# A change to a kernel

A Trainium2 kernel in raw Bass for eight cores. Each change is traced through the code before it is run; then its result is given, and at the end why.

## The inputs

The reference program's inputs, by name, type and shape, before any split over the cores:

~~~text
x: float32 [16, 512, 64, 64]
L0_conv_K_w: float32 [49, 512]
L0_conv_K_b: float32 [49]
L0_conv_conv0_w: float32 [512, 512]
L0_conv_conv0_b: float32 [512]
L0_conv_ln_w: float32 [512, 7, 7]
L0_conv_ln_b: float32 [512, 7, 7]
L0_conv_conv1_w: float32 [512, 512]
L0_conv_conv1_b: float32 [512]
L1_conv_weights1: float32 [64, 64, 64, 64]
L1_conv_weights2: float32 [64, 64, 64, 64]
~~~

## The kernel

This version passes the check below. Parts that the changes do not touch are left out, as marked.

~~~python
import numpy as np
from contextlib import ExitStack
import concourse.bass as bass
from concourse import mybir
from concourse.alu_op_type import AluOpType as ALU
F32 = mybir.dt.float32
ACT = mybir.ActivationFunctionType
AX = mybir.AxisListType
P = 128
CORES = 8
B, C, H, W = 16, 512, 64, 64
HW = H * W
K = 7
TAPS = K * K
PAD = K // 2
T = C // P
GN_EPS = 1e-5
LN_EPS = 1e-5
GN_CH = 16
IMGS, OWN = 4, 2
FCH = 64
REST = C - 2 * FCH
# ... lines 23 to 73 stand in the diff
BLOCK_DONE = [1 + max(ORDER.index(FIRST[_b] + _i) for _i in range(BLOCK_STEPS)) for _b in range(IMGS)]
PE_AT = {0: ["mean"], 1: ["var"], 2: ["rims"], 3: ["logit_bias", "logits0"], 4: ["logits1", "logits2"],
# ... lines 76 to 102 left out
HALFK = H // 2 + 1
SGRP = FCH // GN_CH
RI = 2
SPEC = W * RI
KH = W // 2
KPAIRS = (HALFK + 1) // 2
BO = IMGS * FCH
HRB = 2 * RI * IMGS
WRING = 5
MIX_TAIL = 3
# ... lines 113 to 220 stand in the diff
            return ctx.enter_context(nc.semaphore(name))
        self.wts, self.y_blk = wts, y_blk
        self.weights = [shared[:, 0], shared[:, 1]]
        self.img = shared[:, 2:2 + IMGS // 2].rearrange("p b (c w) -> p b c w", w=W)
        self.w_in = [sem(f"w_in{i}") for i in range(WRING)]
        self.img_in = [sem("img_in0"), sem("img_in1")]
        self.pair_in = [sem("pair_in0"), sem("pair_in1")]
    def load_weights(self, eng, kx):
# ... lines 229 to 239 stand in the diff
        def sem(name):
            return ctx.enter_context(nc.semaphore(name))
# ... lines 242 to 253 left out
        ident = sb("ident", [P, P])
        group_avg = sb("group_avg", [P, P])
        all_avg = sb("all_avg", [P, P])
# ... lines 257 to 265 stand in the diff
        dev = sb("dev", [P, T])
        var = sb("var", [P, T])
# ... lines 268 to 274 stand in the diff
        esum = sb("esum", [P, 1])
        rsum = sb("rsum", [P, 1])
        taps_n = sb("taps_n", [P, C])
        fil = sb("fil", [P, T, TAPS])
        fil0 = sb("fil0", [P, T, TAPS])
        fstat = sb("fstat", [P, 6])
# ... lines 281 to 288 stand in the diff
        eturn_ps = bank("eturn_ps")
# ... lines 290 to 308 stand in the diff
        act_root = sem("act_root")
        act_exp = sem("act_exp")
        act_eturn = sem("act_eturn")
        s_stat = sem("s_stat")
        s_dev = sem("s_dev")
        s_var = sem("s_var")
        s_kws = sem("s_kws")
        s_mean_sel = sem("s_mean_sel")
# ... lines 317 to 326 left out
        s_bias_sel = sem("s_bias_sel")
        s_band = sem("s_band")
# ... lines 329 to 336 stand in the diff
        block = ctx.enter_context(nc.Block())
        def schedule(ahead, step, pieces, table):
            done = -1
            for s, n in enumerate(SLOT_STEP):
                done = done if n is None else n
                if ahead:
                    name, count, stage = ahead
                    last = next((i for i, k in enumerate(ORDER) if READY[STEPS[k][0]] > s), NSTEP) - 1
# ... lines 345 to 347 left out
        def _(sp):
            def image(b, j):
# ... lines 350 to 352 left out
                for t in range(T):
                    sp.dma_start(xt[:, t, :].rearrange("p (h n) -> p h n", h=2)[:, :, NB * j:NB * (j + 1)],
                                 cols[t, :, :, NB * j:NB * (j + 1)]).then_inc(x_in[j], 16)
            def turned(b, n):
                n += UNITS // XU * b
                if n >= 2:
                    sp.wait_ge(pe_step["taps"], XU // 2 * (n - 1))
                unit = XU * n % UNITS
                sp.dma_start(x_t[:, n % 2], x_turned[b, :, unit:unit + XU]).then_inc(turned_in[n % 2], 16)
            def next_image(b, j):
                if b + 1 < IMGS:
# ... lines 364 to 386 stand in the diff
            for i in range(2):
                pieces[f"weights{i}"] = lambda b, i=i: in_last(b, lambda: spectral.load_weights(sp, i))
# ... lines 389 to 392 left out
            def step(n, work):
                for piece, b in work:
                    piece(b)
# ... lines 396 to 401 stand in the diff
                        sp.dma_start(dst[:], src).then_inc(consts_in, 16)
                image(0, j)
            for dst, src in dense_loads:
                sp.dma_start(dst[:], src).then_inc(dense_in, 16)
# ... lines 406 to 409 left out
        def _(pool):
            nc.gpsimd.memset(conv.xs[:], 0.0).then_inc(conv.xs_clear, 1)
            nc.gpsimd.memset(bandw[:], 0.0).then_inc(bandw_clear, 1)
# ... lines 413 to 443 left out
        def _(dve):
            v = nc.vector
            steps = [0]
            def done(ins):
                ins.then_inc(dve_step, 1)
                steps[0] += 1
            def settle():
                dve.wait_ge(dve_step, steps[0])
            def stats_of(b, j):
# ... lines 453 to 459 left out
                dve.sem_inc(passed, 1)
# ... lines 461 to 463 left out
                dve.sem_inc(s_stat, 1)
            def group_mean(b):
                dve.wait_ge(pe_step["mean"], b + 1)
                mean = means[:, b % 2]
                done(v.tensor_copy(mean, mean_ps))
                settle()
# ... lines 470 to 490 stand in the diff
                done(v.reciprocal(rstd, root[:]))
# ... lines 492 to 577 left out
            def conv1(b):
                dve.wait_ge(pe_step["conv1"], b + 1)
# ... lines 580 to 584 left out
                settle()
# ... lines 586 to 597 stand in the diff
                settle()
                done(v.tensor_scalar(fsum[:], fsum[:], -1.0, None, ALU.mult))
                settle()
# ... lines 601 to 611 stand in the diff
                pieces[f"logits{i}"] = lambda b, i=i: logits(b, i)
# ... lines 613 to 622 left out
        def _(pe):
            mm = nc.tensor.matmul
            pe.wait_ge(consts_in, NCONST)
            def mean_(b):
                pe.wait_ge(s_stat, b + 1)
                mm(mean_ps, group_avg[:], mv[:, :, 0], start=True, stop=True).then_inc(pe_step["mean"], 1)
            def var_(b):
# ... lines 630 to 640 stand in the diff
                    for t in range(T):
                        ins = mm(zb_ps[TK * h:TK * h + TK], kws[:, t, :], means[:, b % 2, t:t + 1], start=t == 0, stop=t == T - 1)
                ins.then_inc(pe_step["zbias"], 1)
            def logits(b, i):
                if 4 * b + i >= 2:
                    pe.wait_ge(s_z, 4 * b + i - 1)
                for t in range(T):
                    for h in range(2):
                        ins = mm(turn_ps[i % 2][TK * h:TK * h + TK, :], kws[:, t, :],
# ... lines 650 to 723 left out
def forward(nc, conv, spectral, spec, consts):
    with ExitStack() as ctx:
        def sb(name, shape):
            return ctx.enter_context(nc.sbuf_tensor(name, shape, F32))
        def sem(name):
            return ctx.enter_context(nc.semaphore(name))
        img, img_in = spectral.img, spectral.img_in
# ... lines 731 to 734 left out
        fw = sb("fw", [P, SPEC])
        st = sb("st", [P, SGRP, 2, 6])
        mv = sb("mv1", [P, SGRP, 2])
        mean = sb("mean1", [P, SGRP])
        dev = sb("dev1", [P, SGRP])
# ... lines 740 to 743 left out
        h_ps = [ctx.enter_context(nc.psum_tensor(f"h_ps{i}", [P, NB], F32)) for i in range(2)]
        w_ps = [ctx.enter_context(nc.psum_tensor(f"w_ps{i}", [P, NB], F32)) for i in range(2)]
        s_ps = ctx.enter_context(nc.psum_tensor("s_ps", [P, NB], F32))
        consts_in = sem("f_consts_in")
        s_stat, s_dev, s_var, s_root, s_norm = (sem("f_" + n) for n in ("stat", "dev", "var", "root", "norm"))
# ... lines 749 to 758 left out
        NW = HALFK // 3
# ... lines 760 to 763 left out
        def _(sp):
            for dst, src in ((half_avg, consts["half_avg"]), (fh, consts["fh"]), (fw, consts["fw"])):
                sp.dma_start(dst[:], src).then_inc(consts_in, 16)
            spectral.load_weights(sp, 2)
            def steps(*place):
# ... lines 769 to 774 stand in the diff
                for place in ("pair", "mean", "var"):
                    steps(place, b)
                for i in range(NH):
                    steps("rows", b, i)
# ... lines 779 to 784 left out
                steps("after", b)
# ... lines 786 to 794 left out
        def _(dve):
            v = nc.vector
            steps = [0]
            def done(ins):
                ins.then_inc(dve_step, 1)
                steps[0] += 1
            def settle():
                dve.wait_ge(dve_step, steps[0])
            def shifts(*place):
                for n in steps_at(*place):
                    conv.upto("shift", n + SHIFT_AHEAD, lambda m: conv.shift(dve, m))
# ... lines 806 to 817 stand in the diff
                    done(v.bn_aggr(mv[:, g, :], st[:, g].rearrange("p i s -> p (i s)")))
                settle()
                dve.sem_inc(s_stat, 1)
# ... lines 821 to 831 left out
                if b:
                    dve.wait_ge(s_norm, b * SGRP)
# ... lines 834 to 841 left out
                settle()
# ... lines 843 to 849 stand in the diff
                for i in range(NH):
# ... lines 851 to 855 left out
        def _(act):
# ... lines 857 to 864 left out
                steps("pair", b)
                steps("mean", b)
# ... lines 867 to 874 left out
                    steps("rows", b, i)
# ... lines 876 to 884 left out
                steps("after", b)
# ... lines 886 to 900 left out
                steps("pair", b)
                mean_(b)
                steps("mean", b)
# ... lines 904 to 914 left out
                    steps("rows", b, i)
# ... lines 916 to 924 left out
                steps("after", b)
def mix(nc, conv, spectral, spec, cols, consts):
    with ExitStack() as ctx:
        def sb(name, shape):
            return ctx.enter_context(nc.sbuf_tensor(name, shape, F32))
        def sem(name):
            return ctx.enter_context(nc.semaphore(name))
# ... lines 932 to 940 left out
        ident = sb("ident1", [P, P])
        m_ps = [ctx.enter_context(nc.psum_tensor(f"m_ps{i}", [P, NB], F32)) for i in range(2)]
        u_ps = [ctx.enter_context(nc.psum_tensor(f"u_ps{i}", [P, NB], F32)) for i in range(2)]
        t_ps = ctx.enter_context(nc.psum_tensor("t_ps", [P, NB], F32))
# ... lines 945 to 976 left out
        def _(sp):
# ... lines 978 to 985 left out
            def store(p):
                sp.wait_ge(c_copied, p + 1)
                rows = zt[:, p % 2, 0:BO * nk(p)].rearrange("p (k x) -> p k x", x=BO)
                sp.dma_start(cols[:, 2 * p:2 * p + nk(p), :], rows[0:W]).then_inc(z_out[p % 2], 16)
                if im_rows(p):
                    row, first, count = im_rows(p)
                    sp.dma_start(cols[:, row:row + count, :], rows[W:2 * W, first:first + count]).then_inc(z_out[p % 2], 16)
            sp.dma_start(gw[:], consts["gw"]).then_inc(consts_in, 16)
            sp.dma_start(ident[:], consts["ident"]).then_inc(consts_in, 16)
            def steps(numbers):
# ... lines 996 to 1001 stand in the diff
            for p in range(KPAIRS + 1):
# ... lines 1003 to 1010 left out
            conv.wait_stores(sp, NSTEP)
# ... lines 1012 to 1097 left out
        def _(pe):
            mm = nc.tensor.matmul
            pe.wait_ge(consts_in, 32)
            def products(kx):
                pe.wait_ge(w_in[kx % WRING], 16 * (kx // WRING + 1))
                pe.wait_ge(laid, 2 * (kx + 1))
                if kx >= 2:
                    pe.wait_ge(y_copied, kx - 1)
                for m8 in range(KH // 4):
                    for s in range(2):
                        for q in range(4):
                            m = 4 * m8 + q
                            ins = mm(m_ps[kx % 2][QP * q:QP * (q + 1), FCH * m8:FCH * (m8 + 1)], xr[:, kx % 2, m, :],
                                     wk[kx % WRING][:, s, m], start=s == 0, stop=s == 1)
                ins.then_inc(mixed, 1)
# ... lines 1113 to 1137 left out
            for p in range(KPAIRS + 1):
# ... lines 1139 to 1154 left out
                for n in steps[1:]:
# ... lines 1156 to 1162 stand in the diff
            return ctx.enter_context(nc.sbuf_tensor(name, shape, F32))
        def sem(name):
            return ctx.enter_context(nc.semaphore(name))
        PAIRS = IMGS // 2
        PARTS = 4
        COLS = W // 2 // PARTS
        zb = sb("zb", [P, 2, W // 2, P])
        gh = sb("gh", [P, P])
        ps = [ctx.enter_context(nc.psum_tensor(f"d_ps{i}", [P, NB], F32)) for i in range(4)]
# ... lines 1172 to 1188 left out
        def _(pe):
            pe.wait_ge(consts_in, 16)
            for b in range(PAIRS):
                for i in range(ND):
# ... lines 1193 to 1195 left out
                    for j in range(4):
                        ins = nc.tensor.matmul(ps[i % 4][:, P * j:P * (j + 1)], zb[:, b, 4 * i + j, :], gh[:], start=True, stop=True)
                    ins.then_inc(d_done, 1)
        @block.vector
# ... lines 1200 to 1210 stand in the diff
            for b in range(PAIRS):
                act.wait_ge(added, b * ND + ND)
                act.dma_start(pair_rows(out_blk, b), xb[b]).then_inc(out_stored, 16)
            act.wait_ge(out_stored, 16 * PAIRS)
def layer0_constants():
# ... lines 1216 to 1218 left out
    peer = (i[:, None] == (i[None] + TK) % P).astype(f)
    fold = np.zeros((P, TAPS), f)
# ... lines 1221 to 1233 stand in the diff
    turn = (n[:, None] * n[None]) % H
    cos, sin = np.cos(2 * np.pi * turn / H), np.sin(2 * np.pi * turn / H)
    cos[turn == H // 4] = cos[turn == 3 * H // 4] = 0
    sin[turn == H // 2] = 0
    row = (n % EROWS) * EROWS + n // EROWS
    fh = np.zeros((2, H, RI, 2, HALFK))
# ... lines 1240 to 1246 stand in the diff
    rows = np.zeros((H, H))
    rows[:HALFK] = 2 * cos[:HALFK]
    rows[0] /= 2
    rows[HALFK - 1] /= 2
# ... lines 1251 to 1257 stand in the diff
            "gw": gw.reshape(P, P).astype(f), "gh": gh.reshape(P, P).astype(f)}
# ... lines 1259 to 1273 stand in the diff
        backward(nc, spectral.weights[-IMGS // 2:], spectral.pair_in, cols, out_blk, consts)
def channel_order(h):
    first, last, rest = np.arange(FCH), np.arange(C - FCH, C), np.arange(FCH, C - FCH)
    parts = [a.reshape(T, -1) for a in ((first, last)[h], (last, first)[h], rest)]
# ... lines 1278 to 1282 left out
def layer0_layouts(order, K_w, K_b, c0_w, c0_b, ln_w, ln_b, c1_w, c1_b):
# ... lines 1284 to 1291 left out
    return {"kw_t": rows(kw_t), "k_b": k_b.reshape(P, 1), "c0_t": rows(c0_w[order][:, order].T), "c1_t": rows(c1_w[order][:, order].T),
            "c0_b": rows(c0_b[order])[:, :, 0], "c1_b": rows(c1_b[order])[:, :, 0],
            "ln_w": rows(taps(ln_w.reshape(C, TAPS)[order])), "ln_b": rows(taps(ln_b.reshape(C, TAPS)[order]))}
# ... lines 1295 to 1309 stand in the diff
def kernel(x, L0_conv_K_w, L0_conv_K_b, L0_conv_conv0_w, L0_conv_conv0_b, L0_conv_ln_w, L0_conv_ln_b,
# ... lines 1311 to 1318 left out
    shared = [{**layer0_layouts(orders[h], *params), **fixed,
               "wts": weight_rows(np.asarray((L1_conv_weights1, L1_conv_weights2)[h]))} for h in range(2)]
    in_maps = []
    for core in range(CORES):
# ... lines 1323 to 1326 left out
                  "x_steps": step_images(mine[:, quad_order(orders[h])])}
        in_maps.append({f"in_{n}": np.ascontiguousarray(a) for n, a in arrays.items()})
# ... lines 1329 to 1345 stand in the diff
                out[b, channels[2 * FCH:]] = rest[i]
    return out
~~~

## The check

Each version is built for the chip and then run in the instruction-level simulator with its race detector on. The run must end, and the outputs must be finite and agree with the reference within bounds. A version can fail by a data race, a semaphore race, a deadlock, NaN or inf, wrong values, a read of memory that it has not written, or a refusal by the build. The simulator fills memory that was never written with NaN and refuses most reads of bytes that still belong to an earlier tile. The race detector takes semaphore waits and drains, with what follows from them, as order. Queue order serves between TensorE's matmuls and transposes, except in the row-tile case below; on another engine it does not order a compute instruction's write after an earlier compute instruction's read, whatever the distance. It also counts as data races, when nothing orders them, two engines on one PSUM bank and 32-partition quadrant, reads included; two matmuls from different row tiles of one tiling mode into one bank and quadrant; and two Pool instructions in which different Q7 cores both read or both write the same 16 partitions, the cores being counted from each operand's start partition. A wait on an engine's compute instruction covers its earlier compute instructions. Most reads of SBUF or PSUM bytes last written under another tensor's name are refused, padding included.

## Change 1, to the kernel above

~~~diff
--- before.py
+++ after.py
@@ -23,51 +23,64 @@
 EROWS = 8
 KBLK = H // EROWS + 1
 WP = W + 2 * PAD
-ERUN = KBLK * WP
+JW = 2
+WB, WO = WP // JW, W // JW
+ERUN = KBLK * WB
 COPIES = 4
-JQ = 2
+JT = COPIES * JW
 QP = P // COPIES
-QCH = P // (COPIES * EROWS)
-QUADS = P // (QCH * EROWS)
-SLOTS = QCH * QUADS
+PCH = QP // (JW * EROWS)
+QUADS = P // QP
+HALVES = 2
+PAIRQ = QUADS * HALVES
+SLOTS = PCH * PAIRQ
 BAND = 3 * EROWS - 1
-QROW = COPIES * QCH * BAND * JQ
-WIN = 2 * EROWS * JQ
+PROW = JT * PCH * BAND * JW
+WIN = 2 * EROWS * JW
 BLOCK_STEPS, REST_STEPS = FCH // SLOTS, REST // SLOTS
+GSTEPS = BLOCK_STEPS
+GPAIRS = GSTEPS * PAIRQ
+BR = 6
 XR, WR, ST = 3, 4, 3
 RIM_OPS = 3
+EDGE = 2 * KBLK + 2
 TK = 64
 HALF = HW // 2
 NB = 512
 NCH = HALF // NB
-QUADN = C // QCH
-BLOCK_QUADS = FCH // QCH
+QUADN = P
+TPAIRS = T // PCH
+PAIRN = QUADN * TPAIRS
+BLOCK_PAIRS = FCH // PCH
 STEPS, FIRST = [], []
 for _b in range(IMGS):
     FIRST.append(len(STEPS))
-    STEPS += [(_b, QUADS * _s, _s) for _s in range(BLOCK_STEPS)]
+    STEPS += [(_b, PAIRQ * _s, _s) for _s in range(BLOCK_STEPS)]
     if _b < OWN:
-        STEPS += [(_b, 2 * BLOCK_QUADS + QUADS * _s, REST_STEPS * _b + _s) for _s in range(REST_STEPS)]
+        STEPS += [(_b, 2 * BLOCK_PAIRS + PAIRQ * _s, REST_STEPS * _b + _s) for _s in range(REST_STEPS)]
 PERIOD, SPAN = 19, 26
 START = [PERIOD * _b for _b in range(IMGS)]
 READY = [_s + SPAN for _s in START]
 PREP_STEPS = 36
-FORWARD_REST = 2
 SUMS = range(9, 17)
 SUMS_SHARE = 0.5
 def order_steps():
     blocks = [(READY[b], FIRST[b] + i) for b in range(IMGS) for i in range(BLOCK_STEPS)]
     rest = [(READY[b], FIRST[b] + BLOCK_STEPS + i) for b in range(OWN) for i in range(REST_STEPS)]
-    order, slots = [], []
+    order, slots, group = [], [], None
     share = [0 if s <= READY[0] else SUMS_SHARE if any(s - t in SUMS for t in START) else 1 for s in range(READY[-1])]
     for s in range(READY[-1]):
         due = PREP_STEPS * sum(share[:s + 1]) / sum(share) > len(order) + 0.5
-        ready = next((x for x in (blocks, rest) if x and x[0][0] < s), None) if due else None
+        if len(order) % GSTEPS == 0:
+            group = next((x for x in (blocks, rest) if x and x[0][0] < s), None)
+        ready = group if due else None
         slots.append(len(order) if ready else None)
         if ready:
             order.append(ready.pop(0)[1])
     early = len(order)
-    order += [i for _, i in rest[:FORWARD_REST] + blocks + rest[FORWARD_REST:]]
+    while len(order) % GSTEPS:
+        order.append(group.pop(0)[1])
+    order += [i for _, i in blocks + rest]
     return order, slots, early
 ORDER, SLOT_STEP, EARLY = order_steps()
 NSTEP = len(ORDER)
@@ -113,108 +126,135 @@
 MIX_LEAD = 1
 KG = 4
 class Conv:
-    def __init__(self, nc, ctx, x_steps, y_blk, y_rest):
+    def __init__(self, nc, ctx, x_steps, band, y_blk, y_rest):
         def sb(name, shape):
             return ctx.enter_context(nc.sbuf_tensor(name, shape, F32))
         def sem(name):
             return ctx.enter_context(nc.semaphore(name))
-        self.nc, self.x_steps, self.y_blk, self.y_rest = nc, x_steps, y_blk, y_rest
-        self.xs = sb("xs", [P, XR, QUADS, ERUN])
-        self.bands = sb("bands", [P, len(STEPS) * QUADS, WIN])
-        self.ws = sb("ws", [P, WR, QUADS, 2, QCH, WIN // 2])
-        self.ch_mask = sb("ch_mask", [P, QCH])
+        self.nc, self.x_steps, self.band, self.y_blk, self.y_rest = nc, x_steps, band, y_blk, y_rest
+        self.xs = sb("xs", [P, XR, PAIRQ, ERUN])
+        self.bands = sb("bands", [P, BR, GPAIRS, WIN])
+        self.ws = sb("ws", [P, WR, PAIRQ, 2, PCH, WIN // 2])
+        self.ch_mask = sb("ch_mask", [P, PCH])
+        self.edge_mask = sb("edge_mask", [P, EDGE])
+        self.edge = sb("edge", [P, PAIRQ, EDGE])
         self.stage = sb("stage", [P, ST, NB])
-        self.rim = sb("rim", [P, IMGS, QUADN])
-        self.rowrim = sb("rowrim", [P, IMGS, QUADN, 2])
-        self.cbias = sb("cbias", [P, IMGS, C // SLOTS])
+        self.rim = sb("rim", [P, IMGS, PAIRN])
+        self.cbias = sb("cbias", [P, IMGS, C // SLOTS, HALVES])
         self.ps = [ctx.enter_context(nc.psum_tensor(f"conv_ps{i}", [P, NB], F32)) for i in range(2)]
         self.xs_clear = sem("xs_clear")
         self.xs_in = [sem(f"xs_in{i}") for i in range(XR)]
         self.rims_set = sem("rims_set")
         self.cbias_set = sem("cbias_set")
-        self.bands_in = [[sem(f"block_bands_in{i}"), sem(f"rest_bands_in{i}")] for i in range(IMGS)]
+        self.band_stored = sem("band_stored")
+        self.bands_in = [sem(f"bands_in{i}") for i in range(BR)]
+        self.edged = sem("edged")
         self.rimmed = sem("rimmed")
         self.copied = sem("copied")
         self.shifted = sem("shifted")
         self.expanded = sem("expanded")
+        self.half_done = sem("half_done")
         self.step_done = sem("step_done")
         self.evacuated = sem("evacuated")
         self.stored = [sem(f"stored{i}") for i in range(ST)]
-        self.next = {name: 0 for name in ("load", "rim", "expand", "copy", "shift")}
+        self.next = {name: 0 for name in ("load", "bands", "rim", "expand", "copy", "shift")}
     def upto(self, name, last, step):
-        while self.next[name] <= min(last, NSTEP - 1):
+        while self.next[name] <= min(last, (NSTEP // GSTEPS if name == "bands" else NSTEP) - 1):
             step(self.next[name])
             self.next[name] += 1
     def load(self, sp, n):
         if n >= XR:
             sp.wait_ge(self.step_done, n - XR + 1)
-        src = self.x_steps[ORDER[n]].rearrange("p (q w) -> p q w", q=QUADS)
+        src = self.x_steps[ORDER[n]].rearrange("p (q w) -> p q w", q=PAIRQ)
         sp.dma_start(self.xs[0:QP, n % XR], src).then_inc(self.xs_in[n % XR], 16)
     def store(self, sp, n):
-        img, quad, at = STEPS[ORDER[n]]
-        sp.wait_ge(self.evacuated, n + 1)
-        dst = self.y_blk[img, at] if quad < BLOCK_QUADS else self.y_rest[at]
-        sp.dma_start(dst, self.stage[:, n % ST]).then_inc(self.stored[n % ST], 16)
+        img, pair, at = STEPS[ORDER[n]]
+        sp.wait_ge(self.evacuated, HALVES * (n + 1))
+        src = self.stage[:, n % ST]
+        if pair < BLOCK_PAIRS:
+            sp.dma_start(self.y_blk[img, at].rearrange("h p f -> p h f"), src.rearrange("p (h f) -> p h f", h=HALVES)
+                         ).then_inc(self.stored[n % ST], 16)
+        else:
+            sp.dma_start(self.y_rest[at], src).then_inc(self.stored[n % ST], 16)
+    def load_bands(self, sp, g):
+        img, pair, _ = STEPS[ORDER[GSTEPS * g]]
+        sp.wait_ge(self.band_stored, 16 * (img + 1))
+        if g >= BR:
+            sp.wait_ge(self.expanded, 2 * GSTEPS * (g - BR + 1))
+        for e in range(EROWS):
+            row = self.band[img, pair, JW * e:JW * e + WIN]
+            src = bass.AP(row.tensor, row.offset, [[BAND * JW, JT * PCH], [PROW, GPAIRS], [1, WIN]])
+            sp.dma_start(self.bands[e::EROWS, g % BR], src).then_inc(self.bands_in[g % BR], 16)
     def wait_stores(self, eng, steps):
         for r in range(ST):
             eng.wait_ge(self.stored[r], 16 * len(range(r, steps, ST)))
     def rims(self, pool, n):
-        img, quad, _ = STEPS[ORDER[n]]
+        img, pair, _ = STEPS[ORDER[n]]
+        pool.wait_ge(self.rims_set, img + 1)
+        if n:
+            pool.wait_ge(self.rimmed, RIM_OPS * n)
+        pairs = self.rim[0:QP, img, pair:pair + PAIRQ].unsqueeze(2)
+        self.nc.gpsimd.tensor_tensor(
+            self.edge[0:QP], pairs.broadcast_to([QP, PAIRQ, EDGE]),
+            self.edge_mask[0:QP].unsqueeze(1).broadcast_to([QP, PAIRQ, EDGE]), ALU.mult).then_inc(self.edged, 1)
         pool.wait_ge(self.xs_in[n % XR], 16 * (n // XR + 1))
-        pool.wait_ge(self.rims_set, 3 * img + 3)
-        cells = self.xs[0:QP, n % XR].rearrange("p q (k w) -> p q k w", w=WP)
-        quads = slice(quad, quad + QUADS)
-        rows = cells[:, :, ::KBLK - 1, PAD:PAD + W]
+        cells = self.xs[0:QP, n % XR].rearrange("p q (k w) -> p q k w", w=WB)
+        self.nc.gpsimd.tensor_copy(cells[:, :, :, ::WB - 1], pairs.unsqueeze(3).broadcast_to([QP, PAIRQ, KBLK, 2])
+                                   ).then_inc(self.rimmed, 1)
+        pool.wait_ge(self.edged, n + 1)
+        rows = cells[:, :, ::KBLK - 1, 2:WO + 1]
         self.nc.gpsimd.tensor_tensor(
-            rows, rows, self.rowrim[0:QP, img, quads].unsqueeze(3).broadcast_to([QP, QUADS, 2, W]), ALU.add
+            rows, rows, self.edge[0:QP, :, 2 * KBLK:].unsqueeze(3).broadcast_to([QP, PAIRQ, 2, WO - 1]), ALU.add
         ).then_inc(self.rimmed, 1)
-        mean = self.rim[0:QP, img, quads].unsqueeze(2).unsqueeze(3).broadcast_to([QP, QUADS, KBLK, PAD])
-        for lo in (0, PAD + W):
-            self.nc.gpsimd.tensor_copy(cells[:, :, :, lo:lo + PAD], mean).then_inc(self.rimmed, 1)
+        sides = cells[:, :, :, 1:WO + 2:WO]
+        self.nc.gpsimd.tensor_tensor(
+            sides, sides, self.edge[0:QP, :, 0:2 * KBLK].rearrange("p q (k s) -> p q k s", s=2), ALU.add
+        ).then_inc(self.rimmed, 1)
     def expand(self, pool, n):
-        img = STEPS[ORDER[n]][0]
+        g = n // GSTEPS
         if n >= WR:
             pool.wait_ge(self.step_done, n - WR + 1)
-        pool.wait_ge(self.bands_in[img][STEPS[ORDER[n]][1] >= BLOCK_QUADS], 16 * EROWS)
-        q0 = QUADS * ORDER[n]
+        pool.wait_ge(self.bands_in[g % BR], 16 * EROWS * (g // BR + 1))
+        q0 = PAIRQ * (n % GSTEPS)
         for s in range(2):
-            lo = (1 - s) * EROWS * JQ
-            win = self.bands[:, q0:q0 + QUADS, lo:lo + WIN // 2]
+            lo = (1 - s) * EROWS * JW
+            win = self.bands[:, g % BR, q0:q0 + PAIRQ, lo:lo + WIN // 2]
             self.nc.gpsimd.tensor_tensor(
-                self.ws[:, n % WR, :, s], win.unsqueeze(2).broadcast_to([P, QUADS, QCH, WIN // 2]),
-                self.ch_mask[:].unsqueeze(1).unsqueeze(3).broadcast_to([P, QUADS, QCH, WIN // 2]), ALU.mult
+                self.ws[:, n % WR, :, s], win.unsqueeze(2).broadcast_to([P, PAIRQ, PCH, WIN // 2]),
+                self.ch_mask[:].unsqueeze(1).unsqueeze(3).broadcast_to([P, PAIRQ, PCH, WIN // 2]), ALU.mult
             ).then_inc(self.expanded, 1)
     def copy(self, act, n):
         act.wait_ge(self.rimmed, RIM_OPS * (n + 1))
         self.nc.scalar.copy(self.xs[QP:2 * QP, n % XR, :, 0:ERUN - 1], self.xs[0:QP, n % XR, :, 1:ERUN]
                             ).then_inc(self.copied, 1)
     def evacuate(self, act, n):
-        img, quad, _ = STEPS[ORDER[n]]
-        act.wait_ge(self.step_done, n + 1)
+        img, pair, _ = STEPS[ORDER[n]]
         act.wait_ge(self.cbias_set, img + 1)
         if n >= ST:
             act.wait_ge(self.stored[n % ST], 16 * (n // ST))
-        self.nc.scalar.activation(self.stage[:, n % ST], self.ps[n % 2][:], ACT.Identity,
-                                  bias=self.cbias[:, img, quad // QUADS:quad // QUADS + 1]).then_inc(self.evacuated, 1)
+        for half, finished in enumerate((self.half_done, self.step_done)):
+            act.wait_ge(finished, n + 1)
+            part = slice(NB // HALVES * half, NB // HALVES * (half + 1))
+            self.nc.scalar.activation(self.stage[:, n % ST, part], self.ps[n % 2][:, part], ACT.Identity,
+                                      bias=self.cbias[:, img, pair // PAIRQ, half:half + 1]).then_inc(self.evacuated, 1)
     def shift(self, dve, n):
         dve.wait_ge(self.copied, n + 1)
         self.nc.vector.tensor_copy(self.xs[2 * QP:4 * QP, n % XR, :, 0:ERUN - 2], self.xs[0:2 * QP, n % XR, :, 2:ERUN]
                                    ).then_inc(self.shifted, 1)
-    def products(self, pe, n, s):
-        if s == 0:
+    def products(self, pe, n, half):
+        if half == 0:
             pe.wait_ge(self.shifted, n + 1)
             pe.wait_ge(self.expanded, 2 * (n + 1))
             if n >= 2:
-                pe.wait_ge(self.evacuated, n - 1)
-        for jq in range(JQ):
+                pe.wait_ge(self.evacuated, HALVES * (n - 1))
+        part = slice(NB // HALVES * half, NB // HALVES * (half + 1))
+        for s in range(2):
             for q in range(QUADS):
-                lhs = self.ws[:, n % WR, q, s].rearrange("p c (e q) -> p (c e) q", q=JQ)[:, :, jq]
-                rhs = self.xs[:, n % XR, q, :].rearrange("p (k w) -> p k w", w=WP)[
-                    :, s:s + KBLK - 1, COPIES * jq:COPIES * jq + W]
-                ins = self.nc.tensor.matmul(self.ps[n % 2][QP * q:QP * (q + 1), :], lhs, rhs,
-                                            start=s == 0 and jq == 0, stop=s == 1 and jq == JQ - 1)
-        if s == 1:
-            ins.then_inc(self.step_done, 1)
+                pair = QUADS * half + q
+                lhs = self.ws[:, n % WR, pair, s].rearrange("p c (e o) -> p c o e", o=JW)
+                rhs = self.xs[:, n % XR, pair].rearrange("p (k w) -> p k w", w=WB)[:, s:s + KBLK - 1, 0:WO]
+                ins = self.nc.tensor.matmul(self.ps[n % 2][QP * q:QP * (q + 1), part], lhs, rhs, start=s == 0, stop=s == 1)
+        ins.then_inc(self.step_done if half else self.half_done, 1)
 class Spectral:
     def __init__(self, nc, ctx, shared, wts, y_blk):
         def sem(name):
@@ -229,11 +269,11 @@
         eng.dma_start(self.weights[kx % WRING], self.wts[kx]).then_inc(self.w_in[kx % WRING], 16)
     def load_image(self, sp, conv, i):
         conv.wait_stores(sp, BLOCK_DONE[i])
-        src = self.y_blk[i].rearrange("s p f -> (s p f)").rearrange("(n t h w) -> t h n w", t=T, h=H, w=W)
-        for t in range(T):
-            sp.dma_start(self.img[H * (i % 2):H * (i % 2 + 1), i // 2, GN_CH * t:GN_CH * (t + 1)], src[t]
+        src = self.y_blk[i].rearrange("s b p f -> (s b p f)").rearrange("(c o h w) -> o h c w", o=JW, h=H, w=WO)
+        for o in range(JW):
+            sp.dma_start(self.img[H * (i % 2):H * (i % 2 + 1), i // 2, :, WO * o:WO * (o + 1)], src[o]
                          ).then_inc(self.img_in[i // 2], 16)
-def prepare(nc, conv, spectral, xt, x_pix, x_turned, band, ap, consts):
+def prepare(nc, conv, spectral, xt, x_pix, x_turned, ap, consts):
     with ExitStack() as ctx:
         def sb(name, shape):
             return ctx.enter_context(nc.sbuf_tensor(name, shape, F32))
@@ -257,9 +297,8 @@
         peer = sb("peer", [P, P])
         both = sb("both", [P, P])
         fold = sb("fold", [P, TAPS])
-        quad_mask = sb("quad_mask", [P, QUADS])
-        step_mask = sb("step_mask", [P, C // SLOTS])
-        row_mask = sb("row_mask", [P, 2])
+        turn_mask = sb("turn_mask", [P, 2])
+        step_mask = sb("step_mask", [P, C // SLOTS * HALVES])
         stats = sb("stats", [P, T, HW // NB, 6])
         mv = sb("mv", [P, T, 2])
         means = sb("means", [P, 2, T])
@@ -268,7 +307,7 @@
         root = sb("root", [P, T])
         rstds = sb("rstds", [P, 2, T])
         newt = sb("newt", [P, T])
-        mean_sel = sb("mean_sel", [P, COPIES, QCH, EROWS])
+        mean_sel = sb("mean_sel", [P, TPAIRS, JW, PCH, EROWS])
         zbias = sb("zbias", [P, 1])
         zmax = sb("zmax", [P, 1])
         nzmax = sb("nzmax", [P, 1])
@@ -281,8 +320,8 @@
         fmv = sb("fmv", [P, 2])
         ln_s = sb("ln_s", [P, 6])
         fsum = sb("fsum", [P, T])
-        bias_sel = sb("bias_sel", [P, QUADS, QCH, EROWS])
-        bandw = sb("bandw", [P, COPIES, T, BAND, JQ])
+        bias_sel = sb("bias_sel", [P, QUADS, PCH, JW * EROWS])
+        bandw = sb("bandw", [P, TPAIRS, JT, PCH, BAND, JW])
         def bank(name):
             return ctx.enter_context(nc.psum_tensor(name, [P, NB], F32))
         turn_ps = [bank("turn_ps0"), bank("turn_ps1")]
@@ -290,19 +329,18 @@
         taps_ps = bank("taps_ps")
         head_ps = bank("head_ps")
         tail_ps = bank("tail_ps")
-        rim_ps = eturn_ps[:, 0:QUADN]
+        rim_ps = eturn_ps[0:QP, 0:PAIRN]
         mean_ps, var_ps = head_ps[:, 0:T], head_ps[:, T:2 * T]
         zb_ps, peer_ps, tot_ps = head_ps[:, 8:9], head_ps[:, 10:11], head_ps[:, 12:13]
         lnm_ps, lnv_ps = tail_ps[:, 0:1], tail_ps[:, 2:3]
         fil_ps = tail_ps[:, 32:32 + T * TAPS].rearrange("p (t k) -> p t k", t=T)
-        fil2_ps = tail_ps[:, 256:256 + T * TAPS].rearrange("p (t k) -> p t k", t=T)
-        bias_ps = tail_ps[:, 480:480 + C // SLOTS]
+        fil2_ps = tail_ps[:, 236:236 + T * TAPS].rearrange("p (t k) -> p t k", t=T)
+        bias_ps = tail_ps[:, 440:440 + C // SLOTS * HALVES]
         consts_in = sem("consts_in")
         dense_in = sem("dense_in")
         bandw_clear = sem("bandw_clear")
         x_in = [sem(f"x_in{j}") for j in range(NCH)]
         turned_in = [sem("turned_in0"), sem("turned_in1")]
-        band_stored = sem("band_stored")
         passed = sem("passed")
         sp_passed = sem("sp_passed")
         dve_step = sem("dve_step")
@@ -329,8 +367,8 @@
         pe_step = {n: sem("pe_" + n) for n in ("mean", "var", "rims", "zbias", "logits", "peer", "total", "eturn",
                                                 "taps", "fold", "conv0", "lnm", "lnv", "conv1", "cbias")}
         loads = ((group_avg, consts["group_avg"]), (kw, ap["kw_t"]), (kb2, ap["k_b"]), (ident, consts["ident"]),
-                 (peer, consts["peer"]), (both, consts["both"]), (fold, consts["fold"]), (quad_mask, consts["quad_mask"]),
-                 (step_mask, consts["step_mask"]), (row_mask, consts["row_mask"]), (conv.ch_mask, consts["ch_mask"]))
+                 (peer, consts["peer"]), (both, consts["both"]), (fold, consts["fold"]), (turn_mask, consts["turn_mask"]),
+                 (step_mask, consts["step_mask"]), (conv.edge_mask, consts["edge_mask"]), (conv.ch_mask, consts["ch_mask"]))
         dense_loads = ((c0w, ap["c0_t"]), (c1w, ap["c1_t"]), (c0b, ap["c0_b"]), (c1b, ap["c1_b"]),
                        (lnw, ap["ln_w"]), (lnb, ap["ln_b"]), (all_avg, consts["all_avg"]))
         NCONST, NDENSE = 16 * len(loads), 16 * len(dense_loads)
@@ -364,23 +402,18 @@
                     image(b + 1, j)
             def band_out(b):
                 sp.wait_ge(s_band, b + 1)
-                sp.dma_start(band[b], bandw[:].rearrange("p j t u q -> p (j t u q)")).then_inc(band_stored, 16)
+                sp.dma_start(conv.band[b].rearrange("(p t) r -> p (t r)", t=TPAIRS), bandw[:].rearrange("p t j c u q -> p (t j c u q)")
+                             ).then_inc(conv.band_stored, 16)
             def bands_in(b):
-                sp.wait_ge(band_stored, 16 * (b + 1))
-                sp.sem_inc(sp_passed, 1)
-                parts = [(0, BLOCK_QUADS, FIRST[b])]
-                if b < OWN:
-                    parts.append((2 * BLOCK_QUADS, QUADN - 2 * BLOCK_QUADS, FIRST[b] + BLOCK_STEPS))
-                for part, (lo, nq, first) in enumerate(parts):
-                    for e in range(EROWS):
-                        row = band[b, lo, JQ * e:JQ * e + WIN]
-                        src = bass.AP(row.tensor, row.offset, [[BAND * JQ, P // EROWS], [QROW, nq], [1, WIN]])
-                        sp.dma_start(conv.bands[e::EROWS, QUADS * first:QUADS * first + nq, :], src
-                                     ).then_inc(conv.bands_in[b][part], 16)
+                known[0] = b
+            def next_bands(done):
+                last = next((i for i, k in enumerate(ORDER) if STEPS[k][0] > known[0]), NSTEP) // GSTEPS - 1
+                conv.upto("bands", min(last, (done + 1) // GSTEPS + BR - 1), lambda g: conv.load_bands(sp, g))
             def in_last(b, load):
                 if b == IMGS - 1:
                     sp.wait_ge(pe_step["logits"], NCH * IMGS)
                     load()
+            known, done = [-1], [-1]
             pieces = {"band_out": band_out, "bands_in": bands_in}
             for i in range(IMGS - 1):
                 pieces[f"spectral{i}"] = lambda b, i=i: in_last(b, lambda: spectral.load_image(sp, conv, i))
@@ -396,6 +429,8 @@
                 if n is not None:
                     conv.upto("load", n + XR, lambda m: conv.load(sp, m))
                     conv.store(sp, n)
+                    done[0] = n
+                next_bands(done[0])
             for j in range(NCH):
                 if j == NCH - 1:
                     for dst, src in loads:
@@ -470,21 +505,16 @@
                 done(v.tensor_tensor(dev[:], mv[:, :, 0], mean, ALU.subtract))
                 if b:
                     dve.wait_ge(pe_step["rims"], b)
-                v.tensor_copy(mean_sel[:], mean.unsqueeze(1).unsqueeze(3).broadcast_to([P, COPIES, QCH, EROWS])
-                              ).then_inc(s_mean_sel, 1)
-                settle()
-                done(v.tensor_tensor(dev[:], dev[:], dev[:], ALU.mult))
-                settle()
-                v.tensor_tensor(dev[:], dev[:], mv[:, :, 1], ALU.add).then_inc(s_dev, 1)
+                for o in range(JW):
+                    v.tensor_copy(mean_sel[:, :, o], mean.rearrange("p (t c) -> p t c", c=PCH).unsqueeze(3).broadcast_to(
+                        [P, TPAIRS, PCH, EROWS])).then_inc(s_mean_sel, 1)
             def group_var(b):
                 dve.wait_ge(pe_step["var"], b + 1)
                 v.tensor_scalar(var[:], var_ps, GN_EPS, None, ALU.add).then_inc(s_var, 1)
             def rims(b):
                 dve.wait_ge(pe_step["rims"], b + 1)
-                v.tensor_copy(conv.rim[:, b, :], rim_ps).then_inc(conv.rims_set, 1)
-                for side in range(2):
-                    v.tensor_scalar(conv.rowrim[:, b, :, side], rim_ps, row_mask[:, side:side + 1], None, ALU.mult
-                                    ).then_inc(conv.rims_set, 1)
+                v.tensor_copy(conv.rim[0:QP, b].rearrange("p (q t) -> p t q", t=TPAIRS), rim_ps.rearrange("p (t q) -> p t q", t=TPAIRS)
+                              ).then_inc(conv.rims_set, 1)
             def group_rstd(b):
                 rstd = rstds[:, b % 2]
                 dve.wait_ge(act_root, 2 * b + 1)
@@ -586,12 +616,13 @@
                 done(v.tensor_scalar(fil[:, :, TAPS // 2:TAPS // 2 + 1], fil[:, :, TAPS // 2:TAPS // 2 + 1], 1.0, None, ALU.add))
                 settle()
                 if b:
-                    dve.wait_ge(band_stored, 16 * b)
+                    dve.wait_ge(conv.band_stored, 16 * b)
                 else:
                     dve.wait_ge(bandw_clear, 1)
-                rows = fil[:].rearrange("p t (i j) -> p t i j", j=K)
-                for j in range(K):
-                    done(v.tensor_copy(bandw[:, j % COPIES, :, EROWS + 1:EROWS + 1 + K, j // COPIES], rows[:, :, :, j]))
+                rows = fil[:].rearrange("p (t c) (i j) -> p t j c i", c=PCH, j=K)
+                for t in range(TPAIRS):
+                    for o in range(JW):
+                        done(v.tensor_copy(bandw[:, t, o:o + K, :, EROWS + 1:EROWS + 1 + K, o], rows[:, t]))
                 settle()
                 dve.sem_inc(s_band, 1)
                 done(v.tensor_tensor(fsum[:], fsum[:], means[:, b % 2], ALU.mult))
@@ -601,11 +632,12 @@
                 if b:
                     dve.wait_ge(pe_step["cbias"], b)
                 for q in range(QUADS):
-                    v.tensor_scalar(bias_sel[:, q], fsum[:].unsqueeze(2).broadcast_to([P, QCH, EROWS]), quad_mask[:, q:q + 1],
-                                    None, ALU.mult).then_inc(s_bias_sel, 1)
+                    pair = fsum[:, PCH * (q % TPAIRS):PCH * (q % TPAIRS + 1)]
+                    v.tensor_scalar(bias_sel[:, q], pair.unsqueeze(2).broadcast_to([P, PCH, JW * EROWS]),
+                                    turn_mask[:, q // TPAIRS:q // TPAIRS + 1], None, ALU.mult).then_inc(s_bias_sel, 1)
             def bias_out(b):
                 dve.wait_ge(pe_step["cbias"], b + 1)
-                v.tensor_copy(conv.cbias[:, b, :], bias_ps).then_inc(conv.cbias_set, 1)
+                v.tensor_copy(conv.cbias[:, b].rearrange("p s h -> p (s h)"), bias_ps).then_inc(conv.cbias_set, 1)
             pieces = {f.__name__: f for f in (group_mean, group_var, group_rstd, rims, logit_bias, logit_max, peer_max, total,
                                               normalise, taps, conv0, ln_mean, ln_var, ln_relu, conv1, bias_out)}
             for i in range(4):
@@ -630,11 +662,13 @@
                 pe.wait_ge(s_dev, b + 1)
                 mm(var_ps, group_avg[:], dev[:], start=True, stop=True).then_inc(pe_step["var"], 1)
             def rims(b):
-                pe.wait_ge(s_mean_sel, b + 1)
+                pe.wait_ge(s_mean_sel, JW * (b + 1))
                 if b:
-                    pe.wait_ge(conv.rims_set, 3 * b)
-                mm(rim_ps, mean_sel[:].rearrange("p j c e -> p (j c e)"), ident[:], start=True, stop=True
-                   ).then_inc(pe_step["rims"], 1)
+                    pe.wait_ge(conv.rims_set, b)
+                for t in range(TPAIRS):
+                    ins = mm(rim_ps[:, QUADN * t:QUADN * (t + 1)], mean_sel[:, t].rearrange("p o c e -> p (o c e)"), ident[:],
+                             start=True, stop=True)
+                ins.then_inc(pe_step["rims"], 1)
             def logit_bias(b):
                 pe.wait_ge(s_kws, b + 1)
                 for h in range(2):
@@ -769,6 +803,7 @@
                 for n in steps_at(*place):
                     conv.upto("load", n + XR, lambda m: conv.load(sp, m))
                     conv.store(sp, n)
+                    conv.upto("bands", (n + 1) // GSTEPS + BR - 1, lambda g: conv.load_bands(sp, g))
                     if n + 1 == BLOCK_DONE[-1]:
                         spectral.load_image(sp, conv, IMGS - 1)
             for b in range(PAIRS):
@@ -806,12 +841,11 @@
             for b in range(PAIRS):
                 if b:
                     shifts("pair", b)
-                dve.wait_ge(img_in[b], 32 * T)
-                flat = img[:, b].rearrange("p c w -> p (c w)")
-                size = GN_CH * W
+                dve.wait_ge(img_in[b], 32 * JW)
+                groups = img[:, b].rearrange("p (n g) w -> p g n w", g=SGRP)
                 for g in range(SGRP):
                     for i in range(2):
-                        done(v.bn_stats(st[:, g, i, :], flat[:, size * g + NB * i:size * g + NB * (i + 1)]))
+                        done(v.bn_stats(st[:, g, i, :], groups[:, g, GN_CH // 2 * i:GN_CH // 2 * (i + 1)]))
                 settle()
                 dve.sem_inc(passed, 1)
                 for g in range(SGRP):
@@ -843,7 +877,7 @@
                 done(v.tensor_tensor(rstd[:], rstd[:], newt[:], ALU.mult))
                 settle()
                 for g in range(SGRP):
-                    part = flat[:, size * g:size * (g + 1)]
+                    part = groups[:, g]
                     v.tensor_scalar(part, part, mean[:, g:g + 1], rstd[:, g:g + 1], ALU.subtract, ALU.mult).then_inc(s_norm, 1)
                 shifts("mean", b)
                 shifts("var", b)
@@ -996,6 +1030,7 @@
                 for n in numbers:
                     conv.upto("load", n + XR, lambda m: conv.load(sp, m))
                     conv.store(sp, n)
+                    conv.upto("bands", (n + 1) // GSTEPS + BR - 1, lambda g: conv.load_bands(sp, g))
             for g in range(2):
                 load_spec(g)
             steps(lead)
@@ -1156,7 +1191,7 @@
                     conv.products(pe, n, 0)
                     conv.products(pe, n, 1)
 def pair_rows(t, b):
-    return t[2 * b:2 * b + 2].rearrange("i s p f -> (i s p f)").rearrange("(c n) -> c n", n=HW)
+    return t[2 * b:2 * b + 2].rearrange("i s h p f -> (i s h p f)").rearrange("(c n) -> c n", n=HW)
 def backward(nc, xb, xb_in, cols, out_blk, consts):
     with ExitStack() as ctx:
         def sb(name, shape):
@@ -1200,11 +1235,11 @@
         def _(dve):
             for b in range(PAIRS):
                 dve.wait_ge(xb_in[b], 16)
-                img = xb[b].rearrange("p (e k w) -> p w k e", e=EROWS, w=W)
+                img = xb[b].rearrange("p (h w) -> p w h", w=WO)
                 for i in range(ND):
                     dve.wait_ge(d_done, b * ND + i + 1)
-                    px = img[:, 8 * i:8 * i + 8]
-                    nc.vector.tensor_tensor(px, ps[i % 4][:].rearrange("p (w k e) -> p w k e", w=8, e=EROWS), px, ALU.add
+                    px = img[:, 4 * i:4 * i + 4]
+                    nc.vector.tensor_tensor(px, ps[i % 4][:].rearrange("p (w h) -> p w h", w=4), px, ALU.add
                                             ).then_inc(added, 1)
         @block.scalar
         def _(act):
@@ -1221,13 +1256,19 @@
     for h in range(2):
         fold[TK * h + np.arange(TAPS), np.arange(TAPS)] = 1
     ident = np.eye(P, dtype=f)
-    row = EROWS - 1 - i % EROWS
+    row, col = EROWS - 1 - i % EROWS, i % QP // (PCH * EROWS)
+    above, below = row < PAD, row >= PAD
+    edge = np.zeros((P, EDGE), bool)
+    for k in range(KBLK):
+        pad = above if k == 0 else below if k == KBLK - 1 else np.zeros(P, bool)
+        edge[:, 2 * k], edge[:, 2 * k + 1] = pad | (col == 0), pad | (col == 1)
+    edge[:, 2 * KBLK], edge[:, 2 * KBLK + 1] = above, below
     return {"ident": ident, "group_avg": group_avg, "all_avg": np.full((P, P), 1 / P, f), "peer": peer,
             "both": ident + peer, "fold": fold,
-            "ch_mask": (i[:, None] // EROWS % QCH == np.arange(QCH)[None]).astype(f),
-            "quad_mask": (i[:, None] % QUADS == np.arange(QUADS)[None]).astype(f),
-            "step_mask": (i[:, None] // QUADS == np.arange(C // SLOTS)[None]).astype(f),
-            "row_mask": np.stack([row < PAD, row >= PAD], 1).astype(f)}
+            "ch_mask": (i[:, None] // EROWS % PCH == np.arange(PCH)[None]).astype(f),
+            "turn_mask": (i[:, None] % 2 == np.arange(2)[None]).astype(f),
+            "step_mask": (i[:, None] // 2 == np.arange(C // SLOTS * HALVES)[None]).astype(f),
+            "edge_mask": edge.astype(f)}
 def layer1_constants():
     f = np.float32
     n = np.arange(H)
@@ -1240,7 +1281,8 @@
     for g in range(2):
         fh[g, :, 0, g], fh[g, :, 1, g] = cos[row, :HALFK], -sin[row, :HALFK]
     fw = np.zeros((RI, W, W, RI))
-    fw[0, :, :, 0], fw[1, :, :, 0], fw[0, :, :, 1], fw[1, :, :, 1] = cos, sin, -sin, cos
+    col = n % WO * JW + n // WO
+    fw[0, :, :, 0], fw[1, :, :, 0], fw[0, :, :, 1], fw[1, :, :, 1] = cos[col], sin[col], -sin[col], cos[col]
     gw = np.zeros((W, RI, RI, W))
     gw[:, 0, 0], gw[:, 1, 0], gw[:, 0, 1], gw[:, 1, 1] = cos, -sin, sin, cos
     gw = gw.reshape(2, KH, RI, RI * W).transpose(1, 0, 2, 3)
@@ -1251,7 +1293,7 @@
     rows[HALFK:] = -2 * sin[1:HALFK - 1]
     rows /= 2 * HW
     gh = np.zeros((2, H, 2, H))
-    gh[0, :, 0], gh[1, :, 1] = rows, rows
+    gh[0, :, 0], gh[1, :, 1] = rows[:, row], rows[:, row]
     half = np.zeros((P, P))
     half[:H, :H] = half[H:, H:] = 1 / H
     return {"half_avg": half.astype(f), "fh": fh.reshape(P, RI, 2 * HALFK).astype(f), "fw": fw.reshape(P, SPEC).astype(f),
@@ -1259,15 +1301,15 @@
 def build(nc, ap, consts, y_rest, out_blk):
     def scratch(name, shape):
         return nc.dram_tensor(name, shape, F32).ap()
-    band = scratch("band", [IMGS, QUADN, QROW])
-    y_blk = scratch("y_blk", [IMGS, BLOCK_STEPS, P, NB])
+    band = scratch("band", [IMGS, PAIRN, PROW])
+    y_blk = scratch("y_blk", [IMGS, BLOCK_STEPS, HALVES, P, NB // HALVES])
     spec = scratch("spec", [IMGS // 2, P, 2, HALFK, KH * RI])
     cols = scratch("cols", [W, H, BO])
     with ExitStack() as ctx:
-        conv = Conv(nc, ctx, ap["x_steps"], y_blk, y_rest)
+        conv = Conv(nc, ctx, ap["x_steps"], band, y_blk, y_rest)
         shared = ctx.enter_context(nc.sbuf_tensor("xt", [P, T, HW], F32))
         spectral = Spectral(nc, ctx, shared, ap["wts"], y_blk)
-        prepare(nc, conv, spectral, shared, ap["x_pix"], ap["x_turned"], band, ap, consts)
+        prepare(nc, conv, spectral, shared, ap["x_pix"], ap["x_turned"], ap, consts)
         spectral.weights += [ctx.enter_context(nc.sbuf_tensor("wk", [P, HW], F32))[:], shared[:, 2], shared[:, 3]]
         forward(nc, conv, spectral, spec, consts)
         mix(nc, conv, spectral, spec, cols, consts)
@@ -1295,15 +1337,16 @@
 def step_images(x):
     xp = np.zeros((IMGS, C, KBLK * EROWS, WP), np.float32)
     xp[:, :, PAD:PAD + H, PAD:PAD + W] = x
-    xp = xp.reshape(IMGS, C // SLOTS, QUADS, QCH, KBLK, EROWS, WP)[:, :, :, :, :, ::-1]
-    xp = xp.transpose(0, 1, 3, 5, 2, 4, 6).reshape(IMGS, C // SLOTS, QP, QUADS * ERUN)
-    return np.ascontiguousarray(np.stack([xp[b, quad // QUADS] for b, quad, _ in STEPS]))
+    xp = xp.reshape(IMGS, C // SLOTS, PAIRQ, PCH, KBLK, EROWS, WB, JW)[:, :, :, :, :, ::-1]
+    xp = xp.transpose(0, 1, 7, 3, 5, 2, 4, 6).reshape(IMGS, C // SLOTS, QP, PAIRQ * ERUN)
+    return np.ascontiguousarray(np.stack([xp[b, pair // PAIRQ] for b, pair, _ in STEPS]))
 def turned_images(x):
     x = x.reshape(IMGS, C, 2, UNITS // 2, P).transpose(0, 4, 3, 2, 1)
     return np.ascontiguousarray(x).reshape(IMGS, P, UNITS, C)
 def weight_rows(w):
     kx, kw = np.arange(HALFK), np.arange(W)
-    w = w[:, np.arange(FCH).reshape(T, -1).T.reshape(FCH)]
+    channels = np.arange(FCH).reshape(T, -1).T.reshape(FCH)
+    w = w[channels][:, channels]
     both = np.stack([w[:, :, kx], w[:, :, -kx % H][:, :, :, -kw % W]])
     both = both.reshape(2, FCH, FCH, HALFK, 2, KH).transpose(3, 4, 1, 0, 5, 2)
     return np.ascontiguousarray(both).reshape(HALFK, P, 2 * KH * FCH)
@@ -1329,17 +1372,18 @@
     nc = bacc.Bacc("TRN2", target_bir_lowering=False)
     ap = {n[3:]: nc.dram_tensor(n, a.shape, F32, kind="ExternalInput").ap() for n, a in in_maps[0].items()}
     y_rest = nc.dram_tensor("y_rest", [OWN * REST_STEPS, P, NB], F32, kind="ExternalOutput").ap()
-    out_blk = nc.dram_tensor("out_blk", [IMGS, BLOCK_STEPS, P, NB], F32, kind="ExternalOutput").ap()
+    out_blk = nc.dram_tensor("out_blk", [IMGS, BLOCK_STEPS, HALVES, P, NB // HALVES], F32, kind="ExternalOutput").ap()
     build(nc, ap, {n: ap[n] for n in fixed}, y_rest, out_blk)
     r = run_bass_kernel_spmd(nc, in_maps, core_ids=list(range(CORES)))
     def image_rows(a):
-        return np.swapaxes(a, -3, -2).reshape(*a.shape[:-3], H, W)
+        return np.moveaxis(a, (-4, -3, -2, -1), (-1, -3, -4, -2)).reshape(*a.shape[:-4], H, W)
     out = np.empty((B, C, H, W), np.float32)
     for core in range(CORES):
         p, h = divmod(core, 2)
         imgs, channels = core_images(p, h), quad_order(orders[h])
-        blk = image_rows(r.results[core]["out_blk"].reshape(IMGS, FCH, EROWS, KBLK - 1, W))
-        rest = image_rows(r.results[core]["y_rest"].reshape(OWN, REST, EROWS, KBLK - 1, W))
+        blk = image_rows(r.results[core]["out_blk"].reshape(IMGS, FCH, JW, EROWS, KBLK - 1, WO))
+        rest = r.results[core]["y_rest"].reshape(OWN, REST_STEPS, QUADS * PCH, JW, EROWS, HALVES, KBLK - 1, WO)
+        rest = image_rows(np.moveaxis(rest, 5, 2).reshape(OWN, REST, JW, EROWS, KBLK - 1, WO))
         for i, b in enumerate(imgs):
             out[b, channels[:FCH]] = blk[i]
             if i < OWN:
~~~

### Trace

1. The hunks, in order.
- Constants: JW=2, WB=35, WO=32, PCH=2, PAIRQ=8, HALVES=2, GSTEPS=4, GPAIRS=32, BR=6; `order_steps` now orders groups of four steps.
- Conv: `bands` becomes a ring of BR; `edge`, `edge_mask`, `half_done`, `edged`, `band_stored` are new; `rowrim` goes; `cbias` gets halves; store, rims, expand, evacuate and products are rewritten.
- Spectral: `load_image` layout, two DMAs per image.
- prepare buffers: `turn_mask`, `step_mask`, `mean_sel`, `bias_sel`, `bandw`; PSUM slices of eturn_ps and tail_ps.
- prepare SP: `band_out`, `bands_in`, `next_bands`.
- prepare DVE: `group_mean`, `rims`, taps, bias select, `bias_out`. prepare PE: `rims`.
- forward: steps, bn_stats over `groups`, normalise. mix: a `bands` call. backward: views.
- Host constants, scratch shapes, input and output layouts.

2. Constants and space. SLOTS = 2*8 = 16, BLOCK_STEPS = 4, REST_STEPS = 24, NSTEP = 4*4 + 2*24 = 64, so there are 16 groups. Per partition, `bands` goes from 64*4*32*4 = 32768 B to 6*32*32*4 = 24576 B. `xs` stays at 30240 B and `ws` at 8192 B. `rim` plus `rowrim` go from 6144 B to 4096 B. Growth is `bandw` 2944, `edge` 640, `cbias` 512, `step_mask` 128 and `edge_mask` 80. The sum falls, so space closes.

3. PSUM slices in tail_ps. fil covers 32..227, fil2 covers 236..431, bias 440..503, all under 512 and disjoint. `rim_ps` is `eturn_ps[0:QP, 0:PAIRN]`, 32 by 256. Each of the two matmuls has a stationary operand of 2*2*8 = 32 columns and writes 128 columns, so the shapes agree.

4. rims operands. `cells[:, :, :, ::WB - 1]` picks columns 0 and 34, two of them. `2:WO + 1` gives 31 columns and `1:WO + 2:WO` gives 1 and 33. RIM_OPS = 3 matches one copy and two adds. The Pool operands are in SBUF. Is an add racing with the copy? The copy writes columns 0 and 34, while the adds touch 2..32 and then 1 and 33, so the bytes differ. The edge buffer is rewritten only after `pool.wait_ge(self.rimmed, RIM_OPS * n)`. This closes.

5. bands. For `band_out`, `(p t) r -> p (t r)` gives 128 by 1472, and bandw holds 2*8*2*23*2 = 1472 elements. `load_bands` reads 16 by 32 by 32 into `bands[e::EROWS, g % BR]`, also 16 by 32 by 32, eight DMAs of 16 each. `expand` waits for `16 * EROWS * (g // BR + 1)` = 128 for g = 0..5 and 256 for g = 6. Reuse at g = 6 waits `expanded` >= 2*4*1 = 8, all of group 0. The counts close.

6. DVE `group_mean`. The new body ends:
`done(v.tensor_tensor(dev[:], mv[:, :, 0], mean, ALU.subtract))`, the wait on rims for b > 0, then two copies into `mean_sel[:, :, o]`, each with `.then_inc(s_mean_sel, 1)`. PE `rims` waits `s_mean_sel` >= JW*(b+1): 2 at b = 0, 8 at b = 3, which matches.
The removed lines include more than the old copy: `settle()`, the squaring `done(v.tensor_tensor(dev[:], dev[:], dev[:], ALU.mult))`, another `settle()`, and `v.tensor_tensor(dev[:], dev[:], mv[:, :, 1], ALU.add).then_inc(s_dev, 1)`.
Were these moved elsewhere? The hunk goes straight on to `def group_var(b):`, whose body is context, and no added line anywhere in the diff names `s_dev` or squares `dev`. The hunk header's 21 old and 16 new lines match the lines listed, so nothing is hidden inside it.

7. The waits that go with the removed block. PE `var_` keeps `pe.wait_ge(s_dev, b + 1)` before `mm(var_ps, group_avg[:], dev[:], ...)`. At b = 0 it needs 1. In the passing code the one increment per image in `group_mean` supplies 1, 2, 3, 4 for b = 0..3. After the change the value stays 0. Does forward's `s_dev` help? It is a separate semaphore, `f_dev`, in another function. Lines 492 to 577 are left out, but they are unchanged, and no increment outside `group_mean` is printed.
So PE stops in `var_(0)`. DVE `group_var(0)` waits `pe_step["var"]` >= 1, which only that matmul gives. `var` therefore never gets written, and DVE stops too. PE waits for ever for a count that no engine gives, and DVE waits on PE.

8. When is that met? `PE_AT` has mean at 0 and var at 1. READY[0] is 26 and the first conv step needs `x[0][0] < s`, so slot 27 at the earliest. No conv product has been issued when PE stops. Before the stop, image 0 runs its statistics, the mean matmul, the mean copy with its `settle()`, and the two `mean_sel` copies. Those two write disjoint halves (o = 0 and o = 1) and read `mean`, which is settled. No race or NaN comes earlier from the changed lines.

9. evacuate and products. PE issues `products(pe, n, 0)` into `ps[n % 2]` columns 0..255 and increments `half_done`. It then issues half 1 into columns 256..511 of the same bank with no wait for ACT's read. ACT waits `half_done` >= n + 1 and reads columns 0..255 of that bank. For n = 0, ACT reads bank `conv_ps0` while PE writes it in all four quadrants. The Trainium skill's page "PSUM — Partial Sum Buffer" says that two engines on one bank and quadrant collide even at disjoint columns. This is a second real fault, a bank conflict. It lies behind the stop of step 7, so it is not reached. The second `start=True` also clears the bits of half 0, whose sums are complete, so accumulation itself is sound.

10. Remaining places. `load_image` brings 2 images * 2 DMAs * 16 = 64, equal to `32 * JW`. bn_stats takes 8*64 = 512 elements. backward views 4*128 = 512 elements on both sides. `evacuated` rises by 2 per step, and `HALVES * (n - 1)` and `HALVES * (n + 1)` follow that. These close.

11. Weighing. The lost `s_dev` increment blocks PE at the first image's variance on every schedule, before any conv step. The bank conflict between the two halves would come only later. The forecast is a deadlock: PE in `var_(0)` and DVE in `group_var(0)`.

Verdict before the run: it deadlocks (chance of passing: 2 in 100).

### Result

The version was refused by the build.

~~~text
AssertionError: matmul: the stationary operand (lhsT) lowers to [[2048, 128], [16, 2], [1, 2], [2, 8]], which must be a [K, M] pattern with exactly one free dimension (got 4 dims including the partition dim); slice or rearrange lhsT so its free dims merge (the compiler back end: "RHS AP can only have one free dimension")
  line 757, in _: schedule(None, step, pieces, PE_AT)
  line 384, in schedule: step(n, [(pieces[name], b) for b in range(IMGS) for name in table.get(s - START[b], ())])
  line 750, in step: conv.products(pe, n, 0)
  line 256, in products: ins = self.nc.tensor.matmul(self.ps[n % 2][QP * q:QP * (q + 1), part], lhs, rhs, start=s == 0, stop=s == 1)
~~~

## Trying a fix

The message rejects `lhs` in `products`. After the partition pair [2048, 128], c has [16, 2], o has [1, 2] and e has [2, 8]. The new `p c (e o) -> p c o e` asks for c, o, e order from bytes stored c, e, o, so the free dims cannot merge; one contiguous run of 32 is needed. `expand` must store o before e, in one Pool instruction per o to keep three free dims; a semaphore on the second covers the first. Changing the product order instead would move every output layout. Steps 6 and 7 hold: the `s_dev` block must return. Step 9 holds: both evacuations need `step_done`. `bands_in` also lost its wait and `sp_passed` increment; left-out waits likely count it, so both return.

~~~diff
--- before.py
+++ after.py
@@ -154,5 +154,4 @@
         self.shifted = sem("shifted")
         self.expanded = sem("expanded")
-        self.half_done = sem("half_done")
         self.step_done = sem("step_done")
         self.evacuated = sem("evacuated")
@@ -219,9 +218,11 @@
         for s in range(2):
             lo = (1 - s) * EROWS * JW
-            win = self.bands[:, g % BR, q0:q0 + PAIRQ, lo:lo + WIN // 2]
-            self.nc.gpsimd.tensor_tensor(
-                self.ws[:, n % WR, :, s], win.unsqueeze(2).broadcast_to([P, PAIRQ, PCH, WIN // 2]),
-                self.ch_mask[:].unsqueeze(1).unsqueeze(3).broadcast_to([P, PAIRQ, PCH, WIN // 2]), ALU.mult
-            ).then_inc(self.expanded, 1)
+            for o in range(JW):
+                win = self.bands[:, g % BR, q0:q0 + PAIRQ, lo + o:lo + WIN // 2:JW]
+                ins = self.nc.gpsimd.tensor_tensor(
+                    self.ws[:, n % WR, :, s, :, EROWS * o:EROWS * (o + 1)],
+                    win.unsqueeze(2).broadcast_to([P, PAIRQ, PCH, EROWS]),
+                    self.ch_mask[:].unsqueeze(1).unsqueeze(3).broadcast_to([P, PAIRQ, PCH, EROWS]), ALU.mult)
+            ins.then_inc(self.expanded, 1)
     def copy(self, act, n):
         act.wait_ge(self.rimmed, RIM_OPS * (n + 1))
@@ -233,6 +234,6 @@
         if n >= ST:
             act.wait_ge(self.stored[n % ST], 16 * (n // ST))
-        for half, finished in enumerate((self.half_done, self.step_done)):
-            act.wait_ge(finished, n + 1)
+        act.wait_ge(self.step_done, n + 1)
+        for half in range(HALVES):
             part = slice(NB // HALVES * half, NB // HALVES * (half + 1))
             self.nc.scalar.activation(self.stage[:, n % ST, part], self.ps[n % 2][:, part], ACT.Identity,
@@ -252,8 +253,9 @@
             for q in range(QUADS):
                 pair = QUADS * half + q
-                lhs = self.ws[:, n % WR, pair, s].rearrange("p c (e o) -> p c o e", o=JW)
+                lhs = self.ws[:, n % WR, pair, s].rearrange("p c m -> p (c m)")
                 rhs = self.xs[:, n % XR, pair].rearrange("p (k w) -> p k w", w=WB)[:, s:s + KBLK - 1, 0:WO]
                 ins = self.nc.tensor.matmul(self.ps[n % 2][QP * q:QP * (q + 1), part], lhs, rhs, start=s == 0, stop=s == 1)
-        ins.then_inc(self.step_done if half else self.half_done, 1)
+        if half:
+            ins.then_inc(self.step_done, 1)
 class Spectral:
     def __init__(self, nc, ctx, shared, wts, y_blk):
@@ -406,4 +408,6 @@
                              ).then_inc(conv.band_stored, 16)
             def bands_in(b):
+                sp.wait_ge(conv.band_stored, 16 * (b + 1))
+                sp.sem_inc(sp_passed, 1)
                 known[0] = b
             def next_bands(done):
@@ -509,4 +513,8 @@
                     v.tensor_copy(mean_sel[:, :, o], mean.rearrange("p (t c) -> p t c", c=PCH).unsqueeze(3).broadcast_to(
                         [P, TPAIRS, PCH, EROWS])).then_inc(s_mean_sel, 1)
+                settle()
+                done(v.tensor_tensor(dev[:], dev[:], dev[:], ALU.mult))
+                settle()
+                v.tensor_tensor(dev[:], dev[:], mv[:, :, 1], ALU.add).then_inc(s_dev, 1)
             def group_var(b):
                 dve.wait_ge(pe_step["var"], b + 1)
~~~

The stationary operand becomes one run of 32 in the output's order, and `expanded` still rises by two per step, so its waits stand. Each image again gives one `s_dev`, and ACT enters a bank only after both halves. No space is added. The main risk is code the build had not reached: `bn_stats` in forward now takes a two-dimensional 8 by 64 input. Left-out lines that name the new layouts are a smaller one. Chance of passing: 57 in 100.

The patched version passed the check.

The run confirms that the patched version builds and passes, though it was not run on a chip. The patch cures the refusal and gives up `half_done`, so ACT's first evacuation no longer overlaps PE's second half. The cause's "one contiguous run of 32 is needed" is too strict: one uniform step would do, as before the change. The wait and `sp_passed` increment in `bands_in` rest on a guess at left-out lines. Change 1 had moved the wait on `band_stored` into `load_bands`, so the band reads were ordered without the returned one; it only places the `sp_passed` increment after the store.

## Why change 1 failed

The rule comes from the message: the stationary operand must be a `[K, M]` pattern with one free dimension. That does not demand adjacent elements. Before the change, `[:, :, jq]` on `(c e) q` left one step of 2 over 4*8 = 32 elements, and that single free dimension protected the matmul.

Behind it stood two further faults, which the build refusal hid. A wait for a count that no instruction supplies never ends, as steps 6 and 7 traced for `s_dev`. Two engines on one PSUM bank and quadrant collide even at disjoint columns, as step 9 said. Before the change `evacuate` waited for `step_done`, which rose only after the last product into the bank. No run showed either fault by itself.

On a chip. The build refuses this version, so no program exists and nothing reaches a chip.

The trace in hindsight. Step 9 read the products body for its banks, semaphores and accumulation bits. It never lowered `lhs`, whose rearrange shows by hand that o has moved outside e. Step 10 closed the remaining places without it.

Steps 6 and 7 found a genuine second fault in the printed code, and the patched version restores the squaring and the `s_dev` add. Whether that fault alone would deadlock was not run. Step 11 ranked it first and forecast a deadlock, which was false: the builder refuses an operand while the program is being made, before any wait is executed.

Step 9's bank conflict is sound by the check's rule on PSUM banks, and was not run by itself either. The patched version waits for `step_done` before both halves.

Step 1 named `bands_in` and step 5 checked the band counts, but neither followed the dropped `sp.sem_inc(sp_passed, 1)`. The patched version restores it as a precaution; its run does not show that the drop was a fault.

To carry over. When a change reorders a matmul's stationary operand through a rearrange, write out its step and count pairs and check that the free dimensions merge into one. Do this before weighing any run-time fault, because a build refusal comes first.
